# A change to a kernel

A Trainium2 kernel in Tile. Each change is traced through the code before it is run; then its result is given, and at the end why.

## The inputs

From the reference program:

~~~python
kernel_name = 'mk_perceiver_d1_seqx_r4_887c45'
~~~

The reference program's inputs, by name, type and shape:

~~~text
x: float32 [16, 64, 1024]
ctx_1024: float32 [16, 1601, 256]
mask_SxS2_ff0: float32 [64, 1601]
L0_attn_w_gate: float32 [2752, 1024]
L0_attn_w_up: float32 [2752, 1024]
L0_attn_w_down: float32 [1024, 2752]
L0_ffn_router_w: float32 [8, 1024]
L0_ffn_router_b: float32 [8]
L0_ffn_A: float32 [8, 16, 1024]
L0_ffn_Bm: float32 [8, 1024, 16]
~~~

## The kernel

This version passes the check below.

~~~python
import math
from contextlib import ExitStack
import concourse.bass as bass
import concourse.tile as tile
from concourse import mybir
from concourse.masks import make_identity
from concourse._compat import with_exitstack
F32 = mybir.dt.float32
I32 = mybir.dt.int32
BF16 = mybir.dt.bfloat16
I16 = mybir.dt.int16
U8 = mybir.dt.uint8
AF = mybir.ActivationFunctionType
ALU = mybir.AluOpType
AX = mybir.AxisListType
PSUM = bass.MemoryType.PSUM
P = 128
B, S, D = 16, 64, 1024
T, C = 1601, 256
HD = 32
NT = B * S // P
NTC = (T + P - 1) // P
TL = T - (NTC - 1) * P
PARTS = [(0, 289), (289, 801), (801, 1089), (1089, T)]
NCH = len(PARTS)
I = 2752
IC = 344
NIC = I // IC
NH = D // P
NIB = (I + P - 1) // P
NCC = NIC // 2
NB = NIB // 2
PARTS_D = [(0, 3), (3, 6), (6, 9), (9, NB)]
HC = D // 2
WC = 3 * HC
GW, DW = NCC * (NH // 2) * IC, NB * HC
NU = 16
assert I % 2 == 0
K_ZERO = I // 2
E, R = 8, 16
SCALING = 8.0 / R
EPS = 1e-5
LOWEST = -3.0e38
@with_exitstack
def tile_perceiver_layer(
    ctx: ExitStack,
    tc: tile.TileContext,
    x_in: bass.AP,
    ctx_v: bass.AP,
    ctx_t: bass.AP,
    mask: bass.AP,
    wg: bass.AP,
    wu: bass.AP,
    wd: bass.AP,
    ra: bass.AP,
    router_b: bass.AP,
    bm: bass.AP,
    out: bass.AP,
):
    nc = tc.nc
    const = ctx.enter_context(tc.tile_pool(name="const", bufs=1))
    dram = ctx.enter_context(
        tc.tile_pool(name="dram", bufs=1, space=bass.MemoryType.DRAM)
    )
    small = ctx.enter_context(tc.tile_pool(name="small", bufs=4))
    ident = const.tile([P, P], F32, name="ident")
    make_identity(nc, ident)
    neg_half = const.tile([P, 1], F32, name="neg_half")
    nc.gpsimd.memset(neg_half, -0.5)
    x = {}
    class InOrder:
        def __init__(self, engine):
            self.engine = engine
        def __getattr__(self, op):
            def emit(*args, **kwargs):
                return tc.keep_in_program_order(getattr(self.engine, op)(*args, **kwargs))
            return emit
    pe, dve, act = InOrder(nc.tensor), InOrder(nc.vector), InOrder(nc.scalar)
    pool, sp_queue = InOrder(nc.gpsimd), InOrder(nc.sync)
    class Norm:
        def __init__(self, xt, name):
            self.xt, self.name = xt, name
            self.st = small.tile([P, 2, 6], F32, tag="st", name=f"st_{name}")
        def half(self, j):
            dve.bn_stats(self.st[:, j, :], self.xt[:, j * 512 : (j + 1) * 512])
        def end(self):
            name = self.name
            mv = small.tile([P, 2], F32, tag="mv", name=f"mv_{name}")
            dve.bn_aggr(mv, self.st)
            ve = small.tile([P, 1], F32, tag="ve", name=f"ve_{name}")
            dve.tensor_scalar(ve, mv[:, 1:2], EPS, None, ALU.add)
            rstd = small.tile([P, 1], F32, tag="rstd", name=f"rstd_{name}")
            pool.tensor_tensor(rstd, ve, neg_half, ALU.pow)
            self.mean, self.rstd = mv[:, 0:1], rstd
    early, late = ExitStack(), ExitStack()
    def new_pool(stack, name, bufs, side="left", space=bass.MemoryType.SB):
        return stack.enter_context(
            tc.tile_pool(name=name, bufs=bufs, side=side, space=space, reuse_waits="tile")
        )
    ps_o = new_pool(ctx, "ps_o", 1, "left", PSUM)
    ffn = ctx.enter_context(ExitStack())
    a1 = new_pool(early, "a1", 1)
    ktp = new_pool(early, "kT", 3)
    qtp = new_pool(early, "qT", 2)
    scp = new_pool(early, "sc", 2)
    xnp = new_pool(late, "xn", 1, "right")
    vp = new_pool(late, "v", 3, "right")
    ptp = new_pool(late, "pT", 8, "right")
    otp = new_pool(late, "oT", 2, "right")
    twp = new_pool(early, "tw", 3)
    xp = new_pool(late, "x", 3, "right")
    ps_s = new_pool(early, "ps_s", 1, "left", PSUM)
    ps_t = new_pool(early, "ps_t", 4, "right", PSUM)
    xs = [dram.tile([P, D], F32, tag=f"xs{i}", name=f"xs{i}") for i in range(NT)]
    ts = [
        dram.tile([4, P, w.shape[2]], F32, tag=f"ts{k}", name=f"ts{k}")
        for k, w in enumerate((wg, wu, wd))
    ]
    sums = {}
    def sum_columns(u):
        w, t = (wg, wu, wd)[u // NU], ts[u // NU]
        n = w.shape[2] // NU
        cols = slice(u % NU * n, (u % NU + 1) * n)
        return [q.rearrange("j p f -> p j f")[:, :, cols] for q in (w, t)], n
    def sums_in(u):
        (w, _), n = sum_columns(u)
        sums[u] = twp.tile([P, 4, DW // NU], F32, tag="tw", name=f"tw{u}")[:, :, :n]
        pool.dma_start(sums[u], w)
    def sums_made(u):
        b11, b12, b21, b22 = (sums[u][:, j, :] for j in range(4))
        pool.tensor_tensor(b12, b12, b11, ALU.subtract)
        pool.tensor_tensor(b22, b22, b12, ALU.subtract)
        pool.tensor_tensor(b11, b22, b11, ALU.subtract)
        pool.tensor_tensor(b21, b21, b22, ALU.subtract)
    def sums_out(u):
        (_, t), _ = sum_columns(u)
        pool.dma_start(t, sums[u])
    def load_x(i, parts=1):
        x[i] = xp.tile([P, D], F32, tag="x", name=f"x{i}")
        for j in range(parts):
            cols = slice(j * D // parts, (j + 1) * D // parts)
            sp_queue.dma_start(x[i][:, cols], x_in[i * P : (i + 1) * P, cols])
    mask2 = a1.tile([P, T], F32, name="mask2")
    qT, kv, oT, rs_tok = {}, {}, {}, {}
    def load_kv(b):
        kT = [ktp.tile([P, T], F32, tag="kT", name=f"kT{b}_{h}") for h in range(2)]
        v = [vp.tile([P, NTC, P], F32, tag="v", name=f"v{b}_{h}") for h in range(2)]
        full = (NTC - 1) * P
        for h in range(2):
            rows = ctx_t[b, h * P : (h + 1) * P]
            if b == h == 0:
                for t0, t1 in PARTS:
                    cols = slice(t0, t1)
                    sp_queue.dma_start(kT[h][:, cols], rows[:, cols])
                    for half in range(2):
                        sp_queue.dma_start(
                            mask2[half * S : (half + 1) * S, cols], mask[:, cols]
                        )
            else:
                sp_queue.dma_start(kT[h], rows)
        for h in range(2):
            cols = ctx_v[b, :, h * P : (h + 1) * P]
            sp_queue.dma_start(
                v[h][:, : NTC - 1, :], cols[:full].rearrange("(c p) d -> p c d", p=P)
            )
            sp_queue.dma_start(v[h][:TL, NTC - 1, :], cols[full:])
        kv[b] = kT, v
    def scaled_rows(i, norm, engine):
        xn = xnp.tile([P, 2, 4, 4, HD], F32, tag="xn", name=f"xn{i}")
        xv = x[i].rearrange("p (h g r d) -> p h r g d", h=2, g=4, r=4)
        for h in range(2):
            engine.tensor_scalar(
                xn[:, h], xv[:, h], norm.mean, norm.rstd, ALU.subtract, ALU.mult
            )
        return xn
    def turn_queries(i, xn, h):
        if h == 0:
            qT[i] = qtp.tile([P, 2, 2, 4, S], F32, tag="qt", name=f"qt{i}")
        pt = ps_t.tile([P, 4, P], F32, tag="pt", name=f"ptq{i}_{h}")
        for r in range(4):
            pe.transpose(pt[:, r, :], xn[:, h, r].rearrange("p g d -> p (g d)"), ident)
        act.activation(
            qT[i][:, h].rearrange("p b r s -> p r b s"),
            pt.rearrange("p r (b s) -> p r b s", b=2),
            AF.Copy, scale=1.0 / math.sqrt(HD),
        )
    class Group:
        def __init__(self, b, h, rh):
            self.b, self.h, self.rh = b, h, rh
            self.name = f"{b}_{h}_{rh}"
            self.sc, self.pT = {}, {}
        def scores(self, c, spare=False):
            b, h, rh = self.b, self.h, self.rh
            if c == 0:
                self.sc = [
                    scp.tile([P, T], F32, tag=f"sc{g}", name=f"sc{g}_{self.name}")
                    for g in range(4)
                ]
                self.mx = small.tile([P, 4, NCH], F32, tag="mx", name=f"mx_{self.name}")
                self.sums = small.tile([P, 4], F32, tag="sums", name=f"sums_{self.name}")
                if (h, rh) == (0, 1) and b + 1 < B:
                    load_kv(b + 1)
            t0, t1 = PARTS[c]
            homes = [[(ps_s, f"ps{g}"), (ps_t, "pt")] for g in range(3)]
            homes.append([(ps_t, "pt"), (ps_o, "po")])
            self.ps = []
            for g in range(4):
                home, tag = homes[g][spare]
                ps = home.tile([P, 512], F32, tag=tag, name=f"ps{g}_{self.name}_{c}")
                self.ps.append(ps)
            for g in range(4):
                rows = slice(g * HD, (g + 1) * HD)
                q = qT[b // 2][rows, h, b % 2, 2 * rh : 2 * rh + 2, :]
                pe.matmul(
                    self.ps[g][:, : t1 - t0],
                    q.rearrange("p r s -> p (r s)"),
                    kv[b][0][h][rows, t0:t1],
                    start=True,
                    stop=True,
                )
        def masked(self, c, heads=range(4)):
            t0, t1 = PARTS[c]
            for g in heads:
                dve.tensor_tensor_reduce(
                    out=self.sc[g][:, t0:t1],
                    in0=self.ps[g][:, : t1 - t0],
                    in1=mask2[:, t0:t1],
                    scale=1.0,
                    scalar=LOWEST,
                    op0=ALU.add,
                    op1=ALU.max,
                    accum_out=self.mx[:, g, c : c + 1],
                )
            if c == NCH - 1 and 2 in heads:
                self.nm = small.tile([P, 4], F32, tag="nm", name=f"nm_{self.name}")
                dve.tensor_reduce(self.nm, self.mx, AX.X, ALU.max, negate=True)
        def softmax(self, g):
            act.activation(
                self.sc[g], self.sc[g], AF.Exp, bias=self.nm[:, g : g + 1], scale=1.0,
                accum_out=self.sums[:, g : g + 1],
            )
        def turn(self, heads):
            copies, rest = [], None
            for g in heads:
                self.pT[g] = ptp.tile([P, NTC, P], F32, tag="pT", name=f"pT{g}_{self.name}")
            parts = [(g, q, q + 4) for g in heads for q in range(0, NTC - 1, 4)]
            for g, c0, c1 in parts + [(g, NTC - 1, NTC) for g in heads]:
                w = min(P, T - c0 * P)
                if w < P and rest:
                    pt = rest
                else:
                    pt = ps_t.tile([P, 4, P], F32, tag="pt", name=f"pt{g}_{self.name}_{c0}")
                k = 0
                if w < P:
                    k, rest = heads.index(g), pt
                for c in range(c0, c1):
                    pe.transpose(
                        pt[:w, k + c - c0, :], self.sc[g][:, c * P : c * P + w], ident
                    )
                copies.append(
                    (self.pT[g][:w, c0:c1, :], pt[:w, k : k + c1 - c0, :])
                )
            return copies
        def values(self, c0, c1):
            if c0 == 0:
                self.po = ps_o.tile([P, 512], F32, tag="po", name=f"po_{self.name}")
                self.po = self.po[:, :P]
            po, v = self.po, kv[self.b][1][self.h]
            for c in range(c0, c1):
                w = min(P, T - c * P)
                for g in range(4):
                    pe.matmul(
                        po[g * HD : (g + 1) * HD, :],
                        v[:w, c, g * HD : (g + 1) * HD],
                        self.pT[g][:w, c, :],
                        start=(c == 0),
                        stop=(c == NTC - 1),
                    )
        def keep(self):
            i, bb = self.b // 2, self.b % 2
            if bb == 0 and self.h == 0 and self.rh == 0:
                oT[i] = otp.tile([P, 2, 4, 2, S], F32, tag="oT", name=f"oT{i}")
                rs_tok[i] = small.tile([P, 2, 4, 4], F32, tag="rs", name=f"rs{i}")
            act.copy(
                oT[i][:, self.h, 2 * self.rh : 2 * self.rh + 2, bb, :],
                self.po.rearrange("p (r s) -> p r s", r=2),
            )
            for rl in range(2):
                dve.reciprocal(
                    rs_tok[i][bb * S : (bb + 1) * S, self.h, 2 * self.rh + rl, :],
                    self.sums[rl * S : (rl + 1) * S, :],
                )
    att = {}
    def finish_tile(i, h, home=ps_t, tag="pt"):
        if h == 0:
            att[i] = xnp.tile([P, 2, 4, 4, HD], F32, tag="xn", name=f"att{i}")
        rows = att[i][:, h]
        pt = home.tile([P, 4, P], F32, tag=tag, name=f"pto{i}_{h}")
        for r in range(4):
            pe.transpose(
                pt[:, r, :], oT[i][:, h, r].rearrange("p b s -> p (b s)"), ident
            )
        def add():
            pool.tensor_tensor(
                rows, rows, rs_tok[i][:, h].unsqueeze(3).to_broadcast([P, 4, 4, HD]),
                ALU.mult,
            )
            xv = x[i].rearrange("p (h g r d) -> p h r g d", h=2, g=4, r=4)
            pool.tensor_tensor(xv[:, h], xv[:, h], rows, ALU.add)
        return (rows, pt.rearrange("p r (g d) -> p r g d", g=4)), add
    load_x(0, 2)
    load_kv(0)
    groups = [Group(b, h, rh) for b in range(B) for h in range(2) for rh in range(2)]
    ng = len(groups)
    norm = Norm(x[0], "q0")
    for j in range(2):
        norm.half(j)
    norm.end()
    xn = scaled_rows(0, norm, dve)
    warm = ps_t.tile([P, 4, P], F32, tag="pt", name="warm")
    for _ in range(24):
        pe.transpose(warm[:, 0, :], ident, ident)
    for h in range(2):
        turn_queries(0, xn, h)
    for group, c in [(groups[0], c) for c in range(NCH)] + [(groups[1], c) for c in range(2)]:
        group.scores(c, spare=c % 2 == 1)
        if c % 2 == 0:
            for _ in range(4):
                pe.transpose(group.ps[3][:, 3 * P :], ident, ident)
        group.masked(c)
    for g in range(2):
        groups[0].softmax(g)
    first, first_xn = (xnp, otp), {}
    for n in range(ng):
        i, m = n // 8 + 1, n % 8
        group = groups[n]
        last = n == ng - 1
        if m == 2 and i < NT:
            load_x(i)
        if m == 4 and n > 8:
            sp_queue.dma_start(xs[i - 2], x[i - 2])
        if n == ng - 3:
            for j in range(2):
                x[j] = xp.tile([P, D], F32, tag="x", name=f"x{j}_f")
                sp_queue.dma_start(x[j], xs[j])
        for d in range(2):
            add = None
            long = (groups[n + 1], 2 * d + 1) if n + 1 < ng and n + d > 0 else None
            short = (groups[n + 1 + d], 2 - 2 * d) if n + 1 + d < ng else None
            if long:
                long[0].scores(long[1])
            if i < NT and d == 1 and m >= 6:
                turn_queries(i, xn, m - 6)
            if n > 8 and 3 <= 2 * m + d <= 4:
                copy, add = finish_tile(i - 2, 1 - d)
                act.copy(*copy)
            copies = group.turn((2 * d, 2 * d + 1))
            on_act = 3 if last else 5
            for copy in copies[:on_act]:
                act.copy(*copy)
            if long:
                long[0].masked(long[1], (3, 0, 1, 2))
            for copy in copies[on_act:]:
                dve.tensor_copy(*copy)
            if short:
                short[0].scores(short[1])
                short[0].masked(short[1])
            if d == 0:
                for g in (2, 3):
                    group.softmax(g)
            elif n + 1 < ng:
                for g in range(2):
                    groups[n + 1].softmax(g)
            if add:
                add()
            if n > 0:
                groups[n - 1].values(*((0, NTC // 2), (NTC // 2, NTC))[d])
                if d == 1:
                    groups[n - 1].keep()
            if d == 1 and 0 <= n - 3 < 3 * NU:
                sums_made(n - 3)
                sums_out(n - 3)
            if d == 1 and 0 <= n - 2 < 3 * NU:
                sums_in(n - 2)
            if i < NT:
                if (m, d) == (4, 0):
                    norm = Norm(x[i], f"q{i}")
                if (m, d) in ((4, 0), (5, 0)):
                    norm.half(m - 4)
                if (m, d) == (5, 1):
                    norm.end()
                    xn = scaled_rows(i, norm, pool)
            if last:
                xn = first[d].tile([P, D], F32, tag=("xn", "oT")[d], name=f"xn_f{d}")
                norm = Norm(x[d], f"f{d}")
                norm.half(0)
                norm.half(1)
                norm.end()
                dve.tensor_scalar(xn, x[d], norm.mean, norm.rstd, ALU.subtract, ALU.mult)
                first_xn[d] = xn
    early.close()
    ring = new_pool(ffn, "ring", 6)
    hsp = new_pool(ffn, "hS", 2)
    sp = {0: new_pool(ffn, "s0", 2)}
    ps_g = new_pool(ffn, "ps_g", 5, "left", PSUM)
    ps_x = new_pool(ffn, "ps_x", 2, "right", PSUM)
    tmu, tmv = new_pool(ffn, "tmu", 2), new_pool(ffn, "tmv", 3)
    selp = mp = rp = sump = xdp = ra_sb = bm_sb = rb_sb = marks = None
    def attention_over():
        nonlocal selp, mp, rp, sump, xdp, ra_sb, bm_sb, rb_sb, marks
        late.close()
        sp[1] = new_pool(ffn, "s1", 4)
        sump = new_pool(ffn, "S1", 1)
        xdp = new_pool(ffn, "xd", 1)
        selp = new_pool(ffn, "sel", 1)
        mw = new_pool(ffn, "moe_w", 1)
        mp = new_pool(ffn, "moe", 1)
        rp = new_pool(ffn, "route", 2)
        marks = ps_o.tile([P, 512], F32, tag="po", name="marks").bitcast(I32)
        ra_sb = mw.tile([P, NH, E + E * R], F32, name="ra_sb")
        nc.scalar.dma_start(ra_sb, ra)
        bm_sb = mw.tile([E * R, D], F32, name="bm_sb")
        nc.scalar.dma_start(bm_sb, bm)
        rb_sb = mw.tile([P, E], F32, name="rb_sb")
        nc.scalar.dma_start(rb_sb, router_b.to_broadcast([P, E]))
    def px_tile(shape, name):
        return ps_x.tile(shape, F32, tag="px", name=name)
    plan = Plan({"pg": 5, "px": 2, "u": 2, "v": 3, "hS": 2, "opening": 1})
    add = plan.add
    s, hS, held_h, hs, a = {}, {}, {}, {}, {}
    A11, A12, A22, S1, S2, S3, S4 = range(7)
    A21 = S3
    PRODUCTS = {
        1: (A11, (0, 0)), 2: (A12, (0, 2)), 3: (S4, (0, 3)), 4: (A22, (1, 2)),
        5: (S1, (1, 1)), 6: (S2, (1, 3)), 7: (S3, (1, 0)),
    }
    ORDER = [6, 1, 2, 5, 7, 3, 4]
    def weight_part(k, quarter, c0, c1, name):
        w = ring.tile([P, WC], F32, tag="w", name=name)[:, : c1 - c0]
        summed, q = quarter
        home = ts[k] if summed else (wg, wu, wd)[k]
        nc.sync.dma_start(w, home[q, :, c0:c1])
        return w
    def quad_turned(src, dst, rank, name, after):
        box, px = {}, plan.hold("px")
        def turn():
            pt = px_tile([P, 4, P], f"pt_{name}")
            for j in range(4):
                pe.transpose(pt[:, j, :], src()[:, j * P : (j + 1) * P], ident)
            box["pt"] = pt
        def copy():
            act.copy(dst(), box["pt"])
        t = add("PE", 0.55, turn, after, rank, takes=px)
        return add("ACT", 0.55, copy, [t], 0, frees=px)
    def normed(rows, xn, rank, name, after, margin=0.0):
        box = {}
        def stats():
            st = small.tile([P, 2, 6], F32, tag="st", name=f"st_{name}")
            for j in range(2):
                dve.bn_stats(st[:, j, :], rows()[:, j * 512 : (j + 1) * 512])
            mv = small.tile([P, 2], F32, tag="mv", name=f"mv_{name}")
            dve.bn_aggr(mv, st)
            ve = small.tile([P, 1], F32, tag="ve", name=f"ve_{name}")
            dve.tensor_scalar(ve, mv[:, 1:2], EPS, None, ALU.add)
            box.update(mv=mv, ve=ve)
        def power():
            rstd = small.tile([P, 1], F32, tag="rstd", name=f"rstd_{name}")
            pool.tensor_tensor(rstd, box["ve"], neg_half, ALU.pow)
            box["rstd"] = rstd
        def scale():
            dve.tensor_scalar(
                xn(), rows(), box["mv"][:, 0:1], box["rstd"], ALU.subtract, ALU.mult
            )
        t = add("DVE", 1.75, stats, after, rank, margin=margin)
        t = add("POOL", 0.6, power, [t], rank)
        return add("DVE", 0.85, scale, [t], rank)
    def widen(k, n, pair, rank, name, first, gated):
        i1, i2 = pair
        done = {i: [None] * NIC for i in pair}
        for c in range(NCC):
            box = {}
            banks = {p: plan.hold("pg") for p in ORDER}
            held_u, opening = plan.hold("u"), plan.hold("opening")
            def unit(p, c=c, box=box):
                factor, quarter = PRODUCTS[p]
                w = weight_part(
                    k, quarter, c * 4 * IC, (c + 1) * 4 * IC, f"w_{name}_{c}_{p}"
                )
                pg = ps_g.tile([P, HC], F32, tag="pg", name=f"pg_{name}_{c}_{p}")
                box[p] = pg[:, :IC]
                for j in range(NH // 2):
                    pe.matmul(
                        box[p], hS[n][:, factor, j, :], w[:, j * IC : (j + 1) * IC],
                        start=(j == 0), stop=(j == NH // 2 - 1),
                    )
            def home(i, half, c=c):
                return s[i][:, (half * NCC + c) * IC : (half * NCC + c + 1) * IC]
            def summed(dst, q0, q1, box=box, c=c, home=home):
                if dst == "u":
                    box[dst] = tmu.tile([P, HC], F32, tag="u", name=f"u_{name}_{c}")[:, :IC]
                elif dst not in box and not gated:
                    box[dst] = home(*dst)
                elif dst not in box:
                    box[dst] = tmv.tile([P, IC], F32, tag="v", name=f"v_{name}_{c}_{dst}")
                if q1:
                    dve.tensor_tensor(box[dst], box[q0], box[q1], ALU.add)
                else:
                    act.copy(box[dst], box[q0])
            def end(dst, box=box, home=home):
                rows = home(*dst)
                if gated:
                    pool.tensor_tensor(rows, rows, box[dst], ALU.mult)
                else:
                    act.activation(rows, rows, AF.Silu)
            def sum_task(args, deps, frees=(), takes=None, engine="DVE", f=summed):
                return add(
                    engine, 0.44, lambda: f(*args), deps, 0, takes=takes, frees=frees
                )
            def ended(dst, dep, frees=None, c=c, f=end):
                i, half = dst
                done[i][half * NCC + c] = add(
                    "POOL" if gated else "ACT", 0.9 if gated else 0.44, lambda: f(dst),
                    [dep] + (gated or []), 0, frees=frees,
                )
            t = {}
            for j, p in enumerate(ORDER):
                t[p] = add(
                    "PE", 2.32, lambda p=p, f=unit: f(p),
                    first(p) + ([t[ORDER[j - 1]]] if j else []), rank,
                    takes=(banks[p], None if j else opening),
                    frees=(
                        opening if p == 7 else None,
                        held_h[n] if (k, c, p) == (1, NCC - 1, 4) else None,
                    ),
                )
            c11, c12, c21, c22 = (i1, 0), (i1, 1), (i2, 0), (i2, 1)
            held = {q: plan.hold("v") if gated else None for q in (c11, c12, c21, c22)}
            t["p1"] = sum_task((c11, 1, None), [t[1]], banks[1], held[c11], "ACT")
            t["u"] = sum_task(("u", 6, c11), [t["p1"], t[6]], banks[6], held_u)
            t["11"] = sum_task((c11, 2, c11), [t["u"], t[2]], banks[2])
            ended(c11, t["11"], held[c11])
            t["12"] = sum_task((c12, 5, "u"), [t["u"], t[5]], (), held[c12])
            t["21"] = sum_task(
                (c21, 7, "u"), [t["12"], t[7]], (banks[7], held_u), held[c21]
            )
            t["22"] = sum_task((c22, 5, c21), [t["21"]], banks[5], held[c22])
            ended(c22, t["22"], held[c22])
            ended(c12, sum_task((c12, 3, c12), [t["12"], t[3]], banks[3]), held[c12])
            ended(
                c21, sum_task((c21, 4, c21), [t["22"], t[4]], banks[4]), held[c21]
            )
        return done
    def gate(pair, n, rank, after):
        i1, i2 = pair
        engine, name, cost = (dve, "DVE", 0.62) if n == 0 else (pool, "POOL", 1.25)
        turned = []
        for i in pair:
            def start(i=i):
                s[i] = sp[i % 6 > 1].tile([P, NIB * P], F32, tag="s", name=f"s{i}")
                if i == i1:
                    hS[n] = hsp.tile([P, 7, NH // 2, P], F32, tag="hS", name=f"hS{n}")
                pool.memset(s[i][:, I:], 0.0)
                if i not in first_xn:
                    nc.sync.dma_start(s[i][:, D : 2 * D], xs[i])
            if i == i1:
                held_h[n] = plan.hold("hS")
            t = add(
                "POOL", 0.1, start, after(i), rank,
                takes=held_h[n] if i == i1 else None,
            )
            if i == i2:
                t.deps.append(began)
            began = t
            if i not in first_xn:
                t = normed(
                    lambda i=i: s[i][:, D : 2 * D], lambda i=i: s[i][:, :D], min(rank, 2),
                    f"f{i}", [t], 3.0,
                )
            for half, q in enumerate((A11, A12) if i == i1 else (A21, A22)):
                turned.append(
                    quad_turned(
                        lambda i=i, half=half: first_xn.get(i, s[i])[
                            :, half * HC : (half + 1) * HC
                        ],
                        lambda q=q: hS[n][:, q], rank, f"f{i}_{half}", [t],
                    )
                )
        def summed(dst, q0, q1, op):
            return lambda: engine.tensor_tensor(
                *(hS[n][:, q].rearrange("p k t -> p (k t)") for q in (dst, q0, q1)), op
            )
        hs[n] = turned
        t11, t12, t21, t22 = turned
        t1 = add(name, cost, summed(S1, A21, A22, ALU.add), [t21, t22], rank)
        t2 = add(name, cost, summed(S2, S1, A11, ALU.subtract), [t1, t11], rank)
        t3 = add(name, cost, summed(S3, A11, A21, ALU.subtract), [t1, t11], rank)
        t4 = add(name, cost, summed(S4, A12, S2, ALU.subtract), [t2, t12], rank)
        ready = {1: t11, 2: t12, 3: t4, 4: t22, 5: t1, 6: t2, 7: t3}
        return widen(0, n, pair, rank, f"g{n}", lambda p: [ready[p]] + (p == 6) * [t1, t3], None)
    def drop_small(pair, n, gated, after, up):
        box = {}
        def magnitudes():
            for j, i in enumerate(pair):
                a[j] = selp.tile([P, I], F32, tag=f"a{j}", name=f"a{i}")
                rank = selp.tile([P, I], I16, tag=f"rank{j}", name=f"rank{n}_{j}")
                box[f"rank{j}"], box[f"keep{j}"] = rank, rank.bitcast(BF16)
                dve.tensor_scalar(
                    a[j].bitcast(I32), s[i][:, :I].bitcast(I32), 0x7FFFFFFF, None,
                    ALU.bitwise_and,
                )
            box["junk0"] = selp.tile([P, I], U8, tag="junk0", name=f"junk{n}")
            box["junk1"] = box["rank1"].bitcast(U8)[:, :I]
            cand = small.tile([P, 2], I32, tag="cand", name=f"cand{n}")
            dve.memset(cand, 1 << 30)
            box["cand"] = cand
            box["over"] = small.tile([P, 2], F32, tag="over", name=f"over{n}")
        t = add("DVE", 3.4, magnitudes, gated[pair[0]] + gated[pair[1]] + after, 1)
        upped = up([t])
        for bit in range(30, -1, -1):
            def below():
                dve.tensor_scalar(
                    box["junk0"], a[0], box["cand"][:, 0:1].bitcast(F32),
                    float(-K_ZERO), ALU.is_lt, ALU.add,
                    accum_out=box["over"][:, 0:1],
                )
            def signs():
                act.activation(
                    box["junk1"], a[1], AF.Sign, bias=box["cand"][:, 1:2].bitcast(F32),
                    scale=-1.0, accum_out=box["over"][:, 1:2],
                )
            def settle(bit=bit):
                gone = marks[:, 2 * bit : 2 * bit + 2]
                dve.tensor_scalar(
                    gone, box["over"], 0.0, float(1 << bit), ALU.is_ge, ALU.mult
                )
                cand = small.tile([P, 2], I32, tag="cand", name=f"cand{n}_{bit}")
                dve.scalar_tensor_tensor(
                    cand, box["cand"], (1 << bit) >> 1, gone,
                    ALU.bitwise_or, ALU.bitwise_xor,
                )
                box["cand"] = cand
                box["over"] = small.tile([P, 2], F32, tag="over", name=f"over{n}_{bit}")
            t0 = add("DVE", 3.15, below, [t], 3)
            t1 = add("ACT", 2.8, signs, [t], 3)
            t = add("DVE", 0.35, settle, [t0, t1], 1)
        def one_short():
            short = small.tile([P, 1], F32, tag="short", name=f"short{n}")
            thr1 = box["cand"][:, 1:2]
            dve.tensor_scalar(
                box["junk1"], a[1], thr1.bitcast(F32), float(-K_ZERO), ALU.is_le,
                ALU.add, accum_out=short,
            )
            step = small.tile([P, 1], I32, tag="step", name=f"step{n}")
            dve.tensor_scalar(step, short, 0.0, None, ALU.is_lt)
            dve.tensor_tensor(thr1, thr1, step, ALU.add)
        t = add("DVE", 3.5, one_short, [t], 2)
        kept = {}
        for j, i in enumerate(pair):
            def balance(j=j):
                b = small.tile([P, 1], F32, tag="bal", name=f"bal{n}_{j}")
                act.activation(
                    box["junk1"], a[j], AF.Sign, bias=box["cand"][:, j : j + 1].bitcast(F32),
                    scale=-1.0, accum_out=b,
                )
                box[f"bal{j}"] = b
            def ranks(j=j):
                thr = box["cand"][:, j : j + 1].bitcast(F32)
                eq = box["junk0"]
                dve.tensor_scalar(eq, a[j], thr, None, ALU.is_equal)
                dve.tensor_tensor_scan(box[f"rank{j}"], eq, eq, 0.0, ALU.add, ALU.max)
            def keep(j=j):
                rank, eq = box[f"rank{j}"], box["junk0"]
                thr = box["cand"][:, j : j + 1].bitcast(F32)
                ties = small.tile([P, 1], F32, tag="ties", name=f"ties{n}_{j}")
                dve.tensor_scalar(
                    ties, rank[:, I - 1 : I], box[f"bal{j}"], 0.5, ALU.subtract, ALU.mult
                )
                dve.scalar_tensor_tensor(eq, rank, ties, eq, ALU.is_gt, ALU.mult)
                dve.scalar_tensor_tensor(
                    box[f"keep{j}"], a[j], thr, eq, ALU.is_gt, ALU.add
                )
            if j == 0:
                tb = [add("ACT", 2.8, lambda j=j, f=balance: f(j), [t], 2) for j in range(2)]
            t = add("DVE", 7.6, ranks, [t] + tb[j:], 2)
            t = add("DVE", 6.4, keep, [t, tb[j]], 2)
            kept[i] = []
            for c in range(NCC):
                def zero(c=c, i=i, j=j):
                    rows, keep = (
                        q[:, :I].rearrange("p (h c) -> p h c", h=2)[
                            :, :, c * IC : (c + 1) * IC
                        ]
                        for q in (s[i], box[f"keep{j}"])
                    )
                    pool.tensor_tensor(rows, rows, keep, ALU.mult)
                deps = [t, upped[i][c], upped[i][NCC + c]]
                kept[i].append(add("POOL", 1.8, zero, deps, 0))
            kept[i] = kept[i] * 2
        return kept, t
    def turned(pair, rank, upped):
        done = {i: [] for i in pair}
        for q in range(0, NIB, 4):
            n = min(4, NIB - q)
            chunks = range(q * P // IC, min(NIC - 1, ((q + n) * P - 1) // IC) + 1)
            for i in pair:
                box, px = {}, plan.hold("px")
                def turn(q=q, n=n, i=i, box=box):
                    pt = px_tile([P, 4, P], f"ptd_{i}_{q}")
                    for c in range(q, q + n):
                        pe.transpose(
                            pt[:, c - q, :], s[i][:, c * P : (c + 1) * P], ident
                        )
                    box["pt"] = pt
                def copy(q=q, n=n, i=i, box=box):
                    act.copy(
                        s[i][:, q * P : (q + n) * P],
                        box["pt"][:, :n, :].rearrange("p c t -> p (c t)"),
                    )
                t = add(
                    "PE", 0.12 * n + 0.1, turn, [upped[i][c] for c in chunks], rank, takes=px
                )
                done[i] += [add("ACT", 0.52, copy, [t], 0, frees=px)] * n
        return done
    def down(pair, n, rank, turns):
        i1, i2 = pair
        box = {}
        banks = {p: plan.hold("pg") for p in PRODUCTS}
        held_u, opening = plan.hold("u"), plan.hold("opening")
        def rows(quarter, j):
            b0, b1 = PARTS_D[j]
            if quarter == S1:
                return box["S1"][:, b0 * P : b1 * P]
            i, half = {
                A11: (i1, 0), S2: (i1, 0), A12: (i1, 1), S4: (i1, 1), S3: (i2, 0),
                A22: (i2, 1),
            }[quarter]
            return s[i][:, (half * NB + b0) * P : (half * NB + b1) * P]
        def turned(i, half, j):
            b0, b1 = PARTS_D[j]
            return turns[i][half * NB + b0 : half * NB + b1]
        def summed(j, dst, q0, q1, op):
            if dst == S1 and "S1" not in box:
                box["S1"] = sump.tile([P, NB * P], F32, tag="S1", name=f"S1_{n}")
            pool.tensor_tensor(rows(dst, j), rows(q0, j), rows(q1, j), op)
        def unit(p, j):
            quarter, weight = PRODUCTS[p]
            b0, b1 = PARTS_D[j]
            if j == 0:
                box[p] = ps_g.tile([P, HC], F32, tag="pg", name=f"pd_{n}_{p}")
            if p == 1 and j == 0:
                for i in pair:
                    x[i] = xdp.tile([P, D], F32, tag=f"x{i % 2}", name=f"xd{i}")
                    nc.sync.dma_start(x[i], xs[i])
            w = weight_part(2, weight, b0 * HC, b1 * HC, f"w_d{n}_{p}_{j}")
            for b in range(b0, b1):
                pe.matmul(
                    box[p], rows(quarter, j)[:, (b - b0) * P : (b - b0 + 1) * P],
                    w[:, (b - b0) * HC : (b - b0 + 1) * HC],
                    start=(b == 0), stop=(b == NB - 1),
                )
        def task(engine, cost, f, args, deps, rank=0, **kw):
            return add(engine, cost, lambda: f(*args), deps, rank, **kw)
        def sum_tasks(dst, q0, q1, op, deps):
            return [
                task("POOL", 1.0, summed, (j, dst, q0, q1, op), deps(j), rank)
                for j in range(len(PARTS_D))
            ]
        def start_u():
            box["u"] = tmu.tile([P, HC], F32, tag="u", name=f"u_d{n}")
            act.copy(box["u"], box[1])
        def end_u():
            dve.tensor_tensor(box["u"], box[6], box["u"], ALU.add)
        def to_x(i, half, what, engine):
            xo = x[i][:, half * HC : (half + 1) * HC]
            engine.tensor_tensor(xo, box[what], xo, ALU.add)
        sums = {
            5: sum_tasks(
                S1, A21, A22, ALU.add, lambda j: turned(i2, 0, j) + turned(i2, 1, j)
            )
        }
        sums[7] = sum_tasks(
            S3, A11, A21, ALU.subtract, lambda j: [sums[5][j]] + turned(i1, 0, j)
        )
        t, parts = {}, []
        def product(p, ready):
            t[p] = []
            for j, (b0, b1) in enumerate(PARTS_D):
                deps = ready(j) + parts[-1:]
                t[p].append(
                    task(
                        "PE", 0.865 * (b1 - b0), unit, (p, j), deps, rank,
                        takes=() if j else (banks[p], opening if p == 1 else None),
                        frees=opening if (p, j) == (6, 0) else None,
                    )
                )
                parts.append(t[p][-1])
        product(1, lambda j: turned(i1, 0, j))
        sums[6] = sum_tasks(
            S2, S1, A11, ALU.subtract, lambda j: [t[1][j], sums[5][j], sums[7][j]]
        )
        product(5, lambda j: [sums[5][j]])
        product(7, lambda j: [sums[7][j]])
        product(6, lambda j: [sums[6][j]])
        product(2, lambda j: turned(i1, 1, j))
        sums[3] = sum_tasks(
            S4, A12, S2, ALU.subtract, lambda j: [t[2][j], t[6][j], sums[6][j]]
        )
        product(3, lambda j: [sums[3][j]])
        product(4, lambda j: turned(i2, 1, j))
        rows_of = {11: (i1, 0), 12: (i1, 1), 21: (i2, 0), 22: (i2, 1)}
        ends = {}
        def added(q, what, frees=(), engine="DVE"):
            deps = ([ends[q]] if q in ends else []) + t[what][-1:]
            ends[q] = task(
                engine, 0.6 if engine == "DVE" else 1.25, to_x,
                (*rows_of[q], what, dve if engine == "DVE" else pool), deps, frees=frees,
            )
        added(11, 1)
        added(12, 5)
        added(22, 5, banks[5])
        added(22, 7)
        added(21, 7, banks[7])
        t["p1"] = task("ACT", 0.52, start_u, (), t[1] + [ends[11]], frees=banks[1], takes=held_u)
        t["u"] = [task("DVE", 0.6, end_u, (), t[6] + [t["p1"]], frees=banks[6])]
        for q in (12, 21, 22):
            added(q, "u", held_u if q == 22 else (), "POOL")
        added(11, 2, banks[2])
        added(12, 3, banks[3])
        added(21, 4, banks[4])
        return {i1: [ends[11], ends[12]], i2: [ends[22], ends[21]]}
    def experts(i, after):
        box = {}
        def row(name, width=E):
            return rp.tile([P, width], F32, tag=name, name=f"{name}_{i}")
        def first_largest(v, nm, name):
            eq, n, one = row(f"eq{name}"), row(f"n{name}"), row(f"one{name}")
            dve.tensor_scalar(eq, v, nm, 0.0, ALU.add, ALU.is_equal)
            dve.tensor_tensor_scan(n, eq, eq, 0.0, ALU.add, ALU.max)
            dve.scalar_tensor_tensor(one, n, 1.0, eq, ALU.is_equal, ALU.mult)
            return one
        def h3T():
            return s[i][:, D : 2 * D].rearrange("p (c t) -> p c t", c=NH)
        def logits():
            pl = px_tile([P, E + E * R], f"pl{i}")
            for k in range(NH):
                pe.matmul(
                    pl, h3T()[:, k, :], ra_sb[:, k, :],
                    start=(k == 0), stop=(k == NH - 1),
                )
            box["pl"] = pl
        def biased():
            lg, nm = row("lg"), row("nm", 1)
            dve.tensor_tensor(lg, box["pl"][:, :E], rb_sb, ALU.add)
            dve.tensor_reduce(nm, lg, AX.X, ALU.max, negate=True)
            box.update(lg=lg, nm=nm)
        def exponentials():
            p = row("p")
            act.activation(p, box["lg"], AF.Exp, bias=box["nm"], scale=1.0)
            box["p"] = p
        def choose():
            lg, nm = box["lg"], box["nm"]
            one1 = first_largest(lg, nm, "1")
            rest, m2, sel = row("rest"), row("m2", 1), row("sel")
            dve.scalar_tensor_tensor(rest, one1, LOWEST, lg, ALU.mult, ALU.add)
            dve.tensor_reduce(m2, rest, AX.X, ALU.max, negate=True)
            one2 = first_largest(rest, m2, "2")
            dve.tensor_tensor(sel, one1, one2, ALU.add)
            box["sel"] = sel
        def weigh():
            wt = row("wt")
            dve.tensor_tensor(wt, box["p"], box["sel"], ALU.mult)
            hw = mp.tile([P, E, R], F32, tag="hw", name=f"hw{i}")
            dve.tensor_tensor(
                hw,
                box["pl"][:, E:].rearrange("p (e r) -> p e r", e=E),
                wt.unsqueeze(2).to_broadcast([P, E, R]),
                ALU.mult,
            )
            box.update(hw=hw, wt=wt)
        def normaliser():
            den, rden, norm = row("den", 1), row("rden", 1), row("norm", 1)
            dve.tensor_reduce(den, box["wt"], AX.X, ALU.add)
            dve.reciprocal(rden, den)
            dve.tensor_scalar(norm, rden, SCALING, None, ALU.mult)
            box["norm"] = norm
        def turn():
            ph = px_tile([P, P], f"ph{i}")
            pe.transpose(ph, box["hw"].rearrange("p e r -> p (e r)"), ident)
            box["ph"] = ph
        def copy():
            hwT = mp.tile([E * R, P], F32, tag="hwT", name=f"hwT{i}")
            act.copy(hwT, box["ph"])
            box["hwT"] = hwT
        t = normed(lambda: x[i], lambda: s[i][:, :D], 1, f"m{i}", after)
        copies, pl, ph = [], plan.hold("px"), plan.hold("px")
        for g in range(2):
            copies.append(
                quad_turned(
                    lambda g=g: s[i][:, g * HC : (g + 1) * HC],
                    lambda g=g: h3T()[:, 4 * g : 4 * g + 4, :], 0, f"m{i}_{g}", [t],
                )
            )
        tl = add("PE", 2.1, logits, copies, 0, takes=pl)
        tb = add("DVE", 0.4, biased, [tl], 1)
        te = add("ACT", 0.6, exponentials, [tb], 0)
        t = add("DVE", 2.1, choose, [tb], 1)
        t = add("DVE", 0.5, weigh, [te, t], 1, frees=pl)
        add("DVE", 0.6, normaliser, [t], 1)
        t = add("PE", 0.2, turn, [t], 0, takes=ph)
        t = add("ACT", 0.3, copy, [t], 0, frees=ph)
        done = []
        for j in range(2):
            cols = slice(j * 512, (j + 1) * 512)
            py = plan.hold("px")
            def back(j=j, cols=cols):
                py = px_tile([P, 512], f"py{i}_{j}")
                pe.matmul(py, box["hwT"], bm_sb[:, cols], start=True, stop=True)
                box["py", j] = py
            def result(j=j, cols=cols):
                dve.scalar_tensor_tensor(
                    s[i][:, cols], box["py", j], box["norm"], x[i][:, cols],
                    ALU.mult, ALU.add,
                )
                nc.sync.dma_start(out[i * P : (i + 1) * P, cols], s[i][:, cols])
            tb = add("PE", 0.9, back, [t], 0, takes=py)
            done.append(add("DVE", 0.7, result, [tb], 0, frees=py))
        return done
    pairs = [(i, i + 1) for i in range(0, NT, 2)]
    order = ["g0", "u0", "g1", "d0", "u1", "g2", "d1", "u2", "g3", "d2", "u3", "d3"]
    rank = {name: 10 + 10 * j for j, name in enumerate(order)}
    gated = [gate(pairs[0], 0, rank["g0"], lambda i: [])]
    t = add("PE", 2.9, lambda: groups[-1].values(0, NTC), [], rank["g0"] - 5)
    t = add("ACT", 0.3, lambda: groups[-1].keep(), [t], 0)
    def end():
        for h in range(2):
            copy, add = finish_tile(NT - 1, h, ps_x, "px")
            act.copy(*copy)
            add()
        nc.sync.dma_start(xs[NT - 1], x[NT - 1])
        attention_over()
    over = add("PE", 1.1, end, [t] + hs[0], rank["g0"] - 5)
    gated += [gate(pairs[n], n, rank[f"g{n}"], lambda i: [over]) for n in (1, 2)]
    ends, chosen = {}, []
    for n, pair in enumerate(pairs):
        kept, t = drop_small(
            pair, n, gated[n], chosen,
            lambda t: widen(1, n, pair, rank[f"u{n}"], f"u{n}", lambda p: t, t),
        )
        chosen = [t]
        turns = turned(pair, rank[f"d{n}"] - 1, kept)
        downed = down(pair, n, rank[f"d{n}"], turns)
        for i in pair:
            ends[i] = experts(i, downed[i])
        if n == 0:
            gated.append(
                gate(pairs[3], 3, rank["g3"], lambda i: ends[i - 6])
            )
    plan.run()
class Plan:
    class Hold:
        def __init__(self, kind):
            self.kind, self.freed_by = kind, None
    class Task:
        def __init__(self, engine, cost, emit, deps, rank, takes, margin):
            self.engine, self.cost, self.emit = engine, cost, emit
            self.deps, self.rank, self.takes, self.margin = list(deps), rank, takes, margin
            self.end = None
    def __init__(self, buffers):
        self.buffers, self.tasks = buffers, []
        self.hold = self.Hold
    def add(self, engine, cost, emit, deps, rank, takes=None, frees=None, margin=0.0):
        holds, frees = (
            [hold for hold in (h if isinstance(h, tuple) else (h,)) if hold]
            for h in (takes, frees)
        )
        task = self.Task(engine, cost, emit, deps, rank, holds, margin)
        for hold in frees:
            hold.freed_by = task
        self.tasks.append(task)
        return task
    def run(self):
        hop = 0.1
        waiting = {e: [] for e in ("PE", "DVE", "ACT", "POOL")}
        for n, task in enumerate(self.tasks):
            task.key = (task.rank, n)
            waiting[task.engine].append(task)
        for tasks in waiting.values():
            tasks.sort(key=lambda task: task.key)
        free = dict.fromkeys(waiting, 0.0)
        taken = {kind: [] for kind in self.buffers}
        now, left = 0.0, len(self.tasks)
        def done(task, engine):
            hops = hop * (task.engine != engine)
            return task.end is not None and task.end + hops <= now + 1e-9
        def free_of(hold):
            held, count = taken[hold.kind], self.buffers[hold.kind]
            return len(held) < count or done(held[-count].freed_by, "")
        while left:
            started = False
            for engine, tasks in waiting.items():
                if free[engine] > now:
                    continue
                for task in tasks:
                    if not all(done(d, engine) for d in task.deps):
                        continue
                    if task.margin and any(d.end + task.margin > now for d in task.deps):
                        continue
                    if not all(free_of(hold) for hold in task.takes):
                        continue
                    for hold in task.takes:
                        taken[hold.kind].append(hold)
                    task.emit()
                    task.end = free[engine] = now + task.cost
                    tasks.remove(task)
                    left -= 1
                    started = True
                    break
            if not started:
                later = [t for t in free.values() if t > now + 1e-9]
                now = min(later + [now + hop]) if later else now + hop
def kernel(
    x,
    ctx_1024,
    mask_SxS2_ff0,
    L0_attn_w_gate,
    L0_attn_w_up,
    L0_attn_w_down,
    L0_ffn_router_w,
    L0_ffn_router_b,
    L0_ffn_A,
    L0_ffn_Bm,
):
    import numpy as np
    import concourse.bacc as bacc
    from concourse.bass_utils import run_bass_kernel_spmd
    ctx_v = np.asarray(ctx_1024)
    w_down = np.pad(np.asarray(L0_attn_w_down), ((0, 0), (0, NIB * P - I)))
    w_down = w_down.reshape(2, HC, 2, NB, P).transpose(2, 0, 4, 3, 1).reshape(4, P, DW)
    router_a = np.concatenate(
        [np.asarray(L0_ffn_router_w), np.asarray(L0_ffn_A).reshape(E * R, D)]
    )
    def wide(w):
        w = np.asarray(w).reshape(2, NCC, IC, 2, NH // 2, P)
        return w.transpose(3, 0, 5, 1, 4, 2).reshape(4, P, GW)
    laid_out = {
        "x": np.asarray(x).reshape(B * S, D),
        "ctx_v": ctx_v,
        "ctx_t": ctx_v.transpose(0, 2, 1),
        "mask": np.asarray(mask_SxS2_ff0),
        "wg": wide(L0_attn_w_gate),
        "wu": wide(L0_attn_w_up),
        "wd": w_down,
        "ra": router_a.reshape(E + E * R, NH, P).transpose(2, 1, 0),
        "router_b": np.asarray(L0_ffn_router_b).reshape(1, E),
        "bm": np.asarray(L0_ffn_Bm).transpose(0, 2, 1).reshape(E * R, D),
    }
    nc = bacc.Bacc("TRN2", target_bir_lowering=False, num_devices=1)
    arrays, args = {}, []
    for name, a in laid_out.items():
        a = np.ascontiguousarray(a)
        arrays[f"in_{name}_dram"] = a
        dt = mybir.dt.from_np(a.dtype)
        args.append(nc.dram_tensor(f"in_{name}_dram", a.shape, dt, kind="ExternalInput").ap())
    args.append(nc.dram_tensor("out_0_dram", (B * S, D), F32, kind="ExternalOutput").ap())
    with tile.TileContext(nc) as tc:
        tile_perceiver_layer(tc, *args)
    r = run_bass_kernel_spmd(nc, [arrays], core_ids=[0])
    return np.asarray(r.results[0]["out_0_dram"]).reshape(B, S, D)
~~~

## The check

Each version is built for the chip and then run in the instruction-level simulator with its race detector on. The run must end, and the outputs must be finite and agree with the reference within bounds. A version can fail by a data race, a semaphore race, a deadlock, NaN or inf, wrong values, a read of memory that it has not written, or a refusal by the build. The simulator fills memory that was never written with NaN and refuses most reads of bytes that still belong to an earlier tile. Tile gives a tile its slot at its first write; tiles of one tag take their slots in the order in which the code first writes them, while other ready work may be reordered; a deadlock over slots is found when the kernel is built.

## Change 1, to the kernel above

~~~diff
--- before.py
+++ after.py
@@ -926,7 +926,7 @@
             done.append(add("DVE", 0.7, result, [tb], 0, frees=py))
         return done
     pairs = [(i, i + 1) for i in range(0, NT, 2)]
-    order = ["g0", "u0", "g1", "d0", "u1", "g2", "d1", "u2", "g3", "d2", "u3", "d3"]
+    order = ["g0", "u0", "g1", "d0", "u1", "g2", "g3", "d1", "u2", "d2", "u3", "d3"]
     rank = {name: 10 + 10 * j for j, name in enumerate(order)}
     gated = [gate(pairs[0], 0, rank["g0"], lambda i: [])]
     t = add("PE", 2.9, lambda: groups[-1].values(0, NTC), [], rank["g0"] - 5)
~~~

### Trace

1. The diff has one hunk, the `order` list. It feeds `rank = {name: 10 + 10 * j ...}`. g3 goes from 90 to 70, d1 from 70 to 80 and u2 from 80 to 90. Nothing else changes: no shape, index, tag, pool size or `deps`. What moves is the emission order in `Plan.run`, and so the first-write order of tags such as `pg`, `u` and `w`.

2. Does g3 overwrite live `s` slots? `sp[i % 6 > 1]` gives i = 6, 7 the two-slot pool of tiles 0 and 1. The start task depends on `ends[i - 6]`, whose tasks emit the last read and the output DMA. An earlier rank cannot pass that dependency, so this closes.

3. Can g3 take the wrong `hS` slot? Holds are g0, g1, g2, g3. g2 starts when u0's last product 4 frees g0's. g3 additionally needs `ends`, which follows u0 and d0, so g2 takes first. g3 then needs `held[-2].freed_by`, u1's last product 4. Order and count stay right.

4. Can the plan loop for ever on holds? A widening chunk opens with product 6 and frees `opening` at 7, having taken five `pg` banks (6, 1, 2, 5, 7). Of the chunk's own products, their freeing sums need only those five, so the banks drain without its 3 or 4. A down phase frees `opening` at (6, 0); its first products 1, 5, 7, 6 need four banks. g3 takes no `v` because `gated` is None. u1 frees `hS` without needing g3. No cycle appears.

5. `xd` tags `x0`/`x1` and `S1` have one slot. The experts of pair 1 should be emitted before d2's `to_x` adds. d2 waits for `turned`, hence for kept rows of pair 2, hence for u2 and selection 2. d1 at rank 80 still precedes u2 at 90, so the experts have roughly a widening phase to finish. This closes.

6. The dangerous tag is `rank{j}`, one slot. `magnitudes` of pair 3 depends only on `chosen`, the last `keep` of pair 2, and on its gate rows. `junk1` is a view of `rank1`, and the first `signs` writes it on ScalarE. The old `rank1` is read by `zero` on GpSimd, which also waits for `upped`. If u2 is unfinished when selection 2 ends, `signs` waits for a `zero` emitted later, behind ScalarE copies of u2: a cycle. Does moving g3 ahead of d1 and u2 cause that?

7. The plan's costs decide. A widening is 4 x 7 x 2.32 = 65; a down is 7 x 11 x 0.865 = 67; turns and experts add about 17 on PE. A bare selection is 3.4 + 31 x 3.5 + 3.5 + about 6 + 28, near 149. DVE sums add about 12 per widening and 5 per down, two experts about 15; ScalarE copies delay `signs` further. Loaded, it is about 190 to 202.

8. First trip: g0 ends near 72. Selection 0 runs to about 270 while PE does u0, g1 and g2. Middle trip: d0, its turns, experts and u1 need about 150, to about 424. g3 can then start after its DMA margin of 3.0, norm and turns, perhaps 15 later, and fills PE until selection 1 ends near 465 to 477. In both orders this part is filler, because d1 and u2 are not ready. At most about 40 of g3 is done and at least 25 to 30 remains.

9. After that point the old order ran d1 and u2, with g3's remainder last. Now the remainder comes first: at least 25 to 30, then about 150 for d1, experts and u2, so u2 ends about 180 or more after selection 2 begins. Selection 2 lasts about 190 to 202, since g3's sums also load it. The margin shrinks from about 45 to about 15 or 20, but on this estimate stays positive. A whole undone g3 (65) would break it; the filler interval argues against that.

10. Last trip: u3 at 110 and d3 at 120 keep their ranks. `magnitudes` of pair 3 has g3 done earlier than before. No later `rank` tile replaces pair 3's.

11. Data dependencies keep values identical under reordering, and the tile framework supplies the semaphores for all engines. The riskiest access is pair 3's first `signs` write into the `rank1` slot; it is closed only if the u2 work that the `zero` tasks of pair 2 need is emitted before that write, which the hand count supports narrowly. The forecast is a pass, with a slot deadlock at build as the main alternative.

Verdict before the run: it passes the check (chance of passing: 66 in 100).

### Result

The version deadlocked.

~~~text
DeadlockException: Deadlock detected!
Tile xd6_18394 (needed by I-18395, InstDMACopy from kernel.py::753) is waiting for a slot of tag 'x0' of pool 'xd' (bufs=1); all of that tag's slots are held by xd4_17679.
Tile rank3_1_17400 (needed by I-17422, InstActivation from kernel.py::76) is waiting for a slot of tag 'rank1' of pool 'sel' (bufs=1); all of that tag's slots are held by rank2_1_16428.
Tile pg_u2_3_7_17504 (needed by I-17505, InstMatmult from kernel.py::76) is waiting for a slot of tag 'pg' of pool 'ps_g' (bufs=5); all of that tag's slots are held by pg_u2_2_4_17438, pg_u2_3_1_17465, pg_u2_3_2_17480, pg_u2_3_5_17497, pg_u2_3_6_17456.
Tile w_u3_0_5_17619 (needed by I-17620, InstDMACopy from kernel.py::442) is waiting for a slot of tag 'w' of pool 'ring' (bufs=6); all of that tag's slots are held by w_u2_3_3_17519, w_u2_3_4_17526, w_u2_3_7_17502, w_u3_0_1_17585, w_u3_0_2_17593, w_u3_0_6_17557.
Tile xd7_18396 (needed by I-18397, InstDMACopy from kernel.py::753) is waiting for a slot of tag 'x1' of pool 'xd' (bufs=1); all of that tag's slots are held by xd5_17681.
If the tiles on a line above must be live at the same time, raise bufs= for their tag or give some of them another tag.
  line 1065, in kernel: with tile.TileContext(nc) as tc:
~~~

## Trying a fix

Step 6 names it: I-17422 (`signs`, `rank3_1`) precedes u2's I-17505, while `rank2_1`, sole slot of `rank1`, awaits pair 2's `zero` tasks. Step 9's estimated margin fails. Selection must wait for those tasks; `chosen` is where that dependency belongs, so g3's early rank stays.

~~~diff
--- before.py
+++ after.py
@@ -947,5 +947,5 @@
             lambda t: widen(1, n, pair, rank[f"u{n}"], f"u{n}", lambda p: t, t),
         )
-        chosen = [t]
+        chosen = kept[pair[0]] + kept[pair[1]]
         turns = turned(pair, rank[f"d{n}"] - 1, kept)
         downed = down(pair, n, rank[f"d{n}"], turns)
~~~

Each `magnitudes` now follows every `zero` of the pair before, so the next write to `rank1` is emitted after all its old readers, whatever the costs predict. The `zero` tasks of the second row tile already follow the last `keep`. Dependencies run from pair to pair, without a cycle. No space is added. Later selections and widenings shift, so an `xd` or `S1` ordering could surface; d3 still waits for a whole selection, leaving that unlikely. Chance of passing: 86 in 100.

The patched version passed the check.

The run confirms that the patched version builds and passes, though not on a chip. It cures the fault and keeps g3 early. It orders a little more than the fault needs: `magnitudes`, the first `below` and the start of the next pair's up widening now also wait, although they do not write `rank1`. The `x0` and `x1` tags still have only rank and time between one pair's experts and the next down phase.

## Why change 1 failed

A one-slot tag passes on only after its old tile's users, and `InOrder` keeps each engine's emission order. Here `signs` of pair 3 held ScalarE while the last `zero` tasks of pair 2 still needed the ScalarE copy `p1` of u2's chunk 3, which was emitted after it, so each waited for the other. Here emitting the old readers before the new first writer rules this out; in general no user of the old tile may be kept behind that writer, or need, directly or through other engines or slots, any work kept behind it. Before the change no dependency put the `zero` tasks first: g3's leftover work, ranked behind u2, could hold selection 3 back through `gated`, and estimated time did the rest.

On a chip. The build stops while the instructions are being ordered, so no program exists and nothing reaches a chip.

The trace in hindsight. Step 6 described the cycle but left open whether the change brings it about, and step 9 answered with a hand estimate: "about 15 or 20, but on this estimate stays positive". The message shows at least eight u2 products emitted after `magnitudes` of pair 3: product 4 of chunk 2 and all seven of chunk 3. That is at least 8 x 2.32 = 18.56 plan units of u2 products still to come when selection 3 began. Step 11 rests its forecast on the same failed estimate.

Step 10 missed what the move removed. `magnitudes` depends on `gated[pair[0]] + gated[pair[1]] + after`. With g3 ranked after u2, g3 work left over when u2 was ready would tend to hold selection 3 back behind u2, through priority together with this dependency. Step 9 itself put 25 to 30 units of g3 in that place, yet counted the old order's safety as a timing margin of 45. Once g3 ranked before d1 and u2, that guard was gone, and nothing in `deps` ordered u2 before selection 3; the patched version states that order through `chosen`. Replaying `Plan.run` with the printed costs would have shown the emission order; a rough sum with a margin of about a tenth of the selection could not settle it.

To carry over. When ranks in a static plan are reordered and the old readers of a tag's slot wait on another phase, look for a dependency that puts those readers, or the work that they wait for, ahead of the first writer of the slot's next tile. If only priority or estimated time does so, replay the plan, and check which dependency the old order made protective.
